# A change to a kernel

A Trainium2 kernel in raw Bass. Each change is traced through the code before it is run; then its result is given, and at the end why.

## The inputs

The reference program's inputs, by name, type and shape:

~~~text
x: float32 [128, 32, 256]
ctx_1024: float32 [128, 257, 256]
L0_xattn_Wq: float32 [256, 256]
L0_xattn_bq: float32 [256]
L0_xattn_Wk: float32 [256, 256]
L0_xattn_bk: float32 [256]
L0_xattn_Wv: float32 [256, 256]
L0_xattn_bv: float32 [256]
L0_attn_Wq: float32 [128, 256]
L0_attn_bq: float32 [128]
L0_attn_Wk: float32 [128, 256]
L0_attn_bk: float32 [128]
L0_attn_Wv: float32 [128, 256]
L0_attn_bv: float32 [128]
L0_attn_Wo: float32 [256, 128]
L0_attn_bo: float32 [256]
L0_ffn_w1: float32 [1024, 256]
L0_ffn_w2: float32 [256, 1024]
L1_xattn_wq: float32 [16, 16, 16]
L1_xattn_bq: float32 [16, 16]
L1_xattn_wk: float32 [16, 16, 16]
L1_xattn_bk: float32 [16, 16]
L1_xattn_wv: float32 [16, 16, 16]
L1_xattn_bv: float32 [16, 16]
L1_xattn_wo: float32 [256, 256]
L1_xattn_bo: float32 [256]
L1_attn_Wq: float32 [256, 256]
L1_attn_bq: float32 [256]
L1_attn_Wk: float32 [256, 256]
L1_attn_bk: float32 [256]
L1_attn_Wv: float32 [256, 256]
L1_attn_bv: float32 [256]
L1_ffn_router_w: float32 [8, 256]
L1_ffn_w1: float32 [8, 256, 1024]
L1_ffn_w2: float32 [8, 1024, 256]
~~~

## The kernel

This version passes the check below. Parts that the changes do not touch are left out, as marked.

~~~python
from contextlib import ExitStack
import numpy as np
import concourse.bass as bass
from concourse import mybir
F32 = mybir.dt.float32
BF16 = mybir.dt.bfloat16
U32 = mybir.dt.uint32
I32 = mybir.dt.int32
ALU = mybir.AluOpType
ACT = mybir.ActivationFunctionType
AX = mybir.AxisListType.X
P = 128
# ... lines 13 to 44 left out
    def at(self, r, k):
        return r * self.per + k
def most_blocks(tokens):
    return (tokens * TOPK + EXP * (P - 1)) // P
def build(nc, t_in, out):
    tiles = t_in["x"].shape[0]
# ... lines 51 to 58 left out
    with top:
# ... lines 60 to 67 left out
        const, at = {}, 0
# ... lines 69 to 73 left out
        zero = keep("zero", [P, D])
# ... lines 75 to 85 left out
        with main:
            loop = main.enter_context(ExitStack())
            closing = stack_phase(nc, first, t_in, const, logits, ps, constants, consts_loaded, zero, contexts, w2, w2_in, table, table_in, tab_i, places, places_in, rt,
# ... lines 89 to 103 left out
    def at(self, tile, name):
        return tile * len(self.names) + self.names.index(name) + 1
# ... lines 106 to 116 left out
def W(eng, s, t, k):
    eng.wait_ge(s.handle, s.at(t, k))
class Routing:
    def __init__(self, sb, sem, tiles):
        self.tiles = tiles
# ... lines 122 to 152 left out
def count_on_tensor(nc, pe, r, const, g, b, total):
    mm = nc.tensor.matmul
# ... lines 155 to 157 left out
    if total:
        mm(b[:, P:P + TOPK * EXP], const["ones"][:], r.run[:, n, :], start=True, stop=True).then_inc(r.total_ps, 1)
    mm(b[:, 0:n * TOPK * EXP], const["before"][:], r.hot_f[:, 0:n, :].rearrange("p t e -> p (t e)"), start=True, stop=False)
    mm(b[:, 0:n * TOPK * EXP], const["ones"][:], r.run[:, 0:n, :].rearrange("p t e -> p (t e)"), start=False, stop=True).then_inc(r.where_ps, 1)
# ... lines 162 to 385 left out
def stack_phase(nc, first, t_in, const, logits, ps, constants, consts_loaded, zero, contexts, w2, w2_in, table, table_in, tab_i, places, places_in, rt,
# ... lines 387 to 416 left out
    def small(part, name, width=1):
        return sb(f"{part}_{name}", [P, width])
# ... lines 419 to 444 left out
    x1, x2 = [[sb(f"{n}_{q}", [P, D]) for q in (0, 1)] for n in ("x1", "x2")]
    xb3_both, x5_both, xn5_both = [sb(n, [P, 2, D]) for n in ("x3_bias", "x5", "x5_norm")]
    xb3, x5, xn5 = [[both[:, q, :] for q in (0, 1)] for both in (xb3_both, x5_both, xn5_both)]
# ... lines 448 to 500 left out
    dve_s = {n: Steps(sem("vector_" + n), v) for n, v in {
# ... lines 502 to 506 left out
        "self1": ["q", "masked", "max", "turned", "probsT", "inv", "x5"],
# ... lines 508 to 518 left out
    v1_ps, o1_ok = unit_sig("x1_values_in_psum"), unit_sig("x1_last_key_added")
# ... lines 520 to 535 left out
    def bank(n):
        return ps[:, n, :]
    B = {"ff_hidden_T": 6, "ro_logits": 4, "s0_scores": 5, "c0_scores": 7, "V0": 5, "ff_down": 6, "rw": 7, "c0_probs_T": 5, "s0_values":
         4, "s0_out": 4, "q1_norm_T": 7, "c0_values": 5, "V1": 6, "q1_q": 7, "s1_norm_T": 4, "c0_att_T": 5, "ro_norm_T": 6, "c0_out": 5, "ff_in_T": 7,
         "s1_q": 4, "ff_up0": 6, "ff_up1": 7, "V2": 6, "V3": 5, "s1_v_scores": 7, "c0_norm_T": 6, "s0_norm_T": 5, "c0_q": 6,
         "s0_qkv": 5, "s1_values": 7, "s1_out": 4}
    def W(eng, s, r, k):
        eng.wait_ge(s.handle, s.at(r, k))
# ... lines 544 to 559 left out
    def at(t, step, *unit):
        name = step.__name__
        left = CLOSING.get(name, int(name in ("unit_own", "unit_inverse", "unit_scaled", "unit_turned") and unit[0] >= 2))
        if 0 <= t < tiles - left:
            step(t, *unit)
    SLOTS = range(-AHEAD, tiles + BEHIND)
    def tensor_steps(pe):
        mm = nc.tensor.matmul
        tr = nc.tensor.transpose
        def product(out, pairs):
            for n, (a, b) in enumerate(pairs):
                t = mm(out, a, b, start=n == 0, stop=n == len(pairs) - 1)
# ... lines 572 to 576 left out
        def route_counts(t):
            g = group_at(t, 2)
            if g is not None:
                W_bank(pe, (t + 4, (act_s["cross0"], "probs")), (t - 1, (dve_s["self1"], "x5")), (t - 2, (dve_s["self1"], "x5")))
                count_on_tensor(nc, pe, rt, const, g, bank(B["rw"]), g == IN_FIRST - 1)
            if t == TABLE_AT:
                W_bank(pe, (t + 4, (act_s["cross0"], "probs")), (t - 1, (dve_s["self1"], "x5")), (t - 2, (dve_s["self1"], "x5")))
# ... lines 584 to 604 left out
        def s1_v_scores(t):
            W(pe, dve_s["self1"], t, "q")
            W_counts(t)
            W_bank(pe, (t + 3, (act_s["ffn"], "gelu1")), (t + 2, (act_s["query1"], "q")), (t - 1, (dve_s["self1"], "x5")))
            product(bank(B["s1_v_scores"])[:, 0:D], [(xnT["self1"][:, k, :], full["a1_Wv"][:, k, :]) for k in range(H)])
            for k in range(H):
                for b in range(NB):
                    i = mm(bank(B["s1_v_scores"])[b * S:(b + 1) * S, D:D + S], q1T[:, k, b * S:(b + 1) * S], xnT["self1"][:, k, b * S:(b + 1) * S], start=k == 0, stop=k == H - 1)
            i.then_inc(pe_s["self1"].handle, 1)
        def s1_values(t):
            W(pe, dve_s["self1"], t, "probsT")
            mm(bank(B["s1_values"])[:, 0:D], probT["self1"][:, 0, :], val["self1"][:], start=True, stop=True).then_inc(pe_s["self1"].handle, 1)
        def ro_norm_T(t):
            W(pe, norm_s["router"], t, "norm")
            W_bank(pe, (t + 3, (o1_ok, 2)), (t + 2, (o1_ok, 3)), (t - 1, (act_s["router"], "normT")))
# ... lines 620 to 627 left out
    def vector_steps(dve):
# ... lines 629 to 644 left out
        def unit_own(t, u):
# ... lines 646 to 650 left out
            v_.tensor_tensor(own[q][:], bank(B[f"V{u}"])[:, 0:OWN1], lastv[q][:], ALU.add).then_inc(o1_ok.handle, 1)
        def unit_inverse(t, u):
            before = unit_before(t, u, 2)
            W(dve, o1_ok, t, u + 1)
# ... lines 655 to 683 left out
        def s1_x5(t):
# ... lines 685 to 689 left out
            v_.scalar_tensor_tensor(x5[q][:], bank(B["s1_values"])[:, 0:D], rinv["self1"][:], xb["self1"][:], ALU.mult, ALU.add).then_inc(dve_s["self1"].handle, 1)
        def ro_moments(t):
            W(dve, dve_s["self1"], t, "x5")
            moments("router", t, x5[t % 2][:])
        def ro_norm(t):
            dve.wait_ge(n_saved[t % 2], (t - t % 2) * 8 + 16)
            normalise("router", t, x5[t % 2][:], xn5[t % 2][:])
# ... lines 697 to 715 left out
    def gpsimd_steps(pool):
# ... lines 717 to 726 left out
        def s1_bias(t):
            W(pool, dve_s["self1_in"], t, "x")
            W_if(pool, t - 1, dve_s["self1"], "x5")
# ... lines 730 to 732 left out
        def unit_scaled(t, u):
# ... lines 734 to 737 left out
            W(pool, o1_ok, t, u + 1)
# ... lines 739 to 741 left out
    def sync_steps(sp):
        def save_x(t):
            W(sp, dve_s["self1"], t, "x5")
            sp.dma_start(out[t], x5[t % 2][:]).then_inc(x_saved[t % 2], 16)
# ... lines 746 to 748 left out
        def load_w2(t):
            W(sp, o1_ok, t, NB)
# ... lines 751 to 757 left out
    with nc.Block() as block:
        @block.sync
        def _(sp):
# ... lines 761 to 780 left out
            def next_batch(t, b):
                if t + RING < tiles:
                    W(sp, o1_ok, t, b + 1)
# ... lines 784 to 823 left out
            sp.dma_start(out[tiles], zero[:]).then_inc(zeroed, 16)
            sp.dma_start(xnorm[tiles], zero[:]).then_inc(zeroed, 16)
# ... lines 826 to 834 left out
        def _(pe):
            mm = nc.tensor.matmul
            tr = nc.tensor.transpose
            pe.wait_ge(zero_ok, 1)
            def keep_busy(n):
                for _ in range(n):
                    mm(ps[:, 3, 0:D], zero[:, 0:P], zero[:], start=True, stop=True)
            keep_busy(10)
            pe.wait_ge(fold_in, 48)
            for h in range(H):
                for k in range(H):
                    mm(ps[:, h, 0:D], setup_w["x0_Wq_T"][:, k, h * P:(h + 1) * P], setup_w["x0_Wk_T"][:, k, :], start=k == 0, stop=k == H - 1)
            for h in range(H):
                for k in range(H):
                    t = mm(ps[:, 5, h:h + 1], setup_w["x0_Wk_T"][:, k, h * P:(h + 1) * P], cols["x0_bq"][:, k:k + 1], start=k == 0, stop=k == H - 1)
# ... lines 850 to 853 left out
            def setup_scales():
                pe.wait_ge(su_q, 3)
                mm(ps[:, 2, 2 * D - 2:2 * D], const["ones"][:], fw_abs[:], start=True, stop=True).then_inc(su_mm, 1)
            def setup_folds():
                pe.wait_ge(setup_in, 16 * NS)
                for h in range(H):
                    for k in range(H):
                        mm(ps[:, h, D:2 * D], setup_w["a1_Wq_T"][:, k, h * P:(h + 1) * P], setup_w["a1_Wk_T"][:, k, :], start=k == 0, stop=k == H - 1)
                for h in range(H):
                    mm(ps[:, 2, h * P:(h + 1) * P], bd["x1_wq"][:, h, :], bd["x1_wk"][:, h, :], start=True, stop=True)
                for j in (0, 1):
                    for h in range(H):
                        mm(ps[h * HS:(h + 1) * HS, 3, j * D:(j + 1) * D], bd["x1_wv"][:, h, j * OWN:(j + 1) * OWN], setup_w["x1_woT"][:, h, :], start=True, stop=True)
                for h in range(H):
                    mm(ps[:, 0, h:1 + h], bd["x1_wk"][:, h, :], cols["x1_bq"][:, h:h + 1], start=True, stop=True)
                for h in range(H):
                    for k in range(H):
                        mm(ps[:, 0, 8 + h:9 + h], setup_w["a1_Wk_T"][:, k, h * P:(h + 1) * P], cols["a1_bq"][:, k:k + 1], start=k == 0, stop=k == H - 1)
                pe.wait_ge(su_cp, 1)
                for k in range(H):
                    t = mm(ps[:, 1, 0:D], bv_rep[:, k, :], setup_w["x1_woT"][:, k, :], start=k == 0, stop=k == H - 1)
                t.then_inc(su_mm, 1)
            product, product_in_halves, route_counts, W_counts, s1_out, s1_norm_T, s1_q, s1_v_scores, s1_values, ro_norm_T, ro_logits = tensor_steps(pe)
            def c0_norm_T(t):
                W(pe, norm_s["cross0"], t, "norm")
                W_bank(pe, (t - 4, (o1_ok, 3)), (t - 2, (act_s["ffn"], "gelu0")), (t - 1, (act_s["cross0"], "q")))
# ... lines 880 to 882 left out
            def c0_q(t):
# ... lines 884 to 886 left out
                for h in range(H):
                    i = product(bank(B["c0_q"])[:, h * P:(h + 1) * P], [(x0_A[:, k, h * P:(h + 1) * P], xnT["cross0"][:, k, :]) for k in range(H)])
                i.then_inc(pe_s["cross0"].handle, 1)
            def c0_scores(t):
# ... lines 891 to 895 left out
                W_bank(pe, (t - 5, (dve_s["self1"], "x5")), (t - 2, (act_s["ffn"], "gelu1")), (t - 1, (act_s["cross0"], "probs")))
                pe.wait_ge(c_in[m], (t - m) // RING * C_IN + C_FIRST)
                for k in range(H):
                    for b in range(NB):
                        i = mm(bank(B["c0_scores"])[b * S:(b + 1) * S, 0:KEYS], qT["cross0"][:, k, b * S:(b + 1) * S], cT[m][:, b, k, :], start=k == 0, stop=k == H - 1)
# ... lines 901 to 903 left out
            def c0_probs_T(t):
# ... lines 905 to 907 left out
                W_bank(pe, (t - 3, (o1_ok, 1)), (t - 1, (dve_s["self0"], "masked")))
# ... lines 909 to 911 left out
            def c0_values(t):
# ... lines 913 to 915 left out
                for k in range(KT):
                    for b in range(NB):
                        i = mm(bank(B["c0_values"])[b * S:(b + 1) * S, 0:D], probT["cross0"][:, k, b * S:(b + 1) * S], cn_heads[t % RING][:, b, k, :, 0:DH], start=k == 0, stop=k == KT - 1)
# ... lines 919 to 933 left out
            def s0_norm_T(t):
                W(pe, norm_s["self0"], t, "norm")
                W_bank(pe, (t - 3, (o1_ok, 4)))
# ... lines 937 to 939 left out
            def s0_qkv(t):
# ... lines 941 to 943 left out
                b = bank(B["s0_qkv"])
# ... lines 945 to 947 left out
            def s0_scores(t):
                W(pe, act_s["self0"], t, "qkv")
                for b in range(NB):
                    i = mm(bank(B["s0_scores"])[b * S:(b + 1) * S, 0:S], qT["self0"][:, 0, b * S:(b + 1) * S], kT[:, 0, b * S:(b + 1) * S], start=True, stop=True)
                i.then_inc(pe_s["self0"].handle, 1)
            def s0_values(t):
                W(pe, dve_s["self0"], t, "probsT")
                W_bank(pe, (t - 6, (dve_s["router"], "logits")), (t - 3, (dve_s["self1_in"], "x")), (t - 1, (dve_s["self0"], "x")))
                mm(bank(B["s0_values"])[:, 0:P], val["self0"][:, 0:HD], probT["self0"][:, 0, :], start=True, stop=True).then_inc(pe_s["self0"].handle, 1)
            def s0_out(t):
                W(pe, act_s["self0"], t, "attT")
                mm(bank(B["s0_out"])[:, 0:D], attT["self0"][:, 0, :], a0_woT[:], start=True, stop=True).then_inc(pe_s["self0"].handle, 1)
            def ff_in_T(t):
                W(pe, dve_s["ffn_in"], t, "quant")
                W_counts(t - 3)
                W_bank(pe, (t - 1, (act_s["query1"], "q")), (t + 1, (act_s["cross0"], "probs")))
                dst = bank(B["ff_in_T"]).bitcast(BF16)
                for h in range(H):
                    i = tr(dst[:, h * P:(h + 1) * P], xq[:, h * P:(h + 1) * P], identb[:])
                i.then_inc(pe_s["ffn_in"].handle, 1)
            def ff_up0(t):
                if t == 0:
                    pe.wait_ge(su_q, SU_Q)
                W(pe, act_s["ffn_in"], t, "inT")
                W_bank(pe, (t - 5, (act_s["router"], "normT")), (t - 2, (o1_ok, 2)), (t - 1, (dve_s["ffn"], "x")), (t + 1, (act_s["cross0"], "q")))
                product(bank(B["ff_up0"]), [(xqT[:, k, :], fw[0][:, k, 0:FF // 2]) for k in range(H)]).then_inc(pe_s["ffn"].handle, 1)
            def ff_up1(t):
                product(bank(B["ff_up1"]), [(xqT[:, k, :], fw[0][:, k, FF // 2:FF]) for k in range(H)]).then_inc(pe_s["ffn"].handle, 1)
            def ff_hidden_T(t):
                W(pe, dve_s["ffn"], t, "quant")
                W_bank(pe, (t + 2, (act_s["cross0"], "q")), (t - 2, (o1_ok, 3)))
                dst = bank(B["ff_hidden_T"]).bitcast(BF16)
                for k in range(FK):
                    i = tr(dst[:, k * P:(k + 1) * P], hq[:, k * P:(k + 1) * P], identb[:])
                i.then_inc(pe_s["ffn"].handle, 1)
            def ff_down(t):
                W(pe, act_s["ffn"], t, "hiddenT")
                product(bank(B["ff_down"])[:, 0:D], [(hqT[:, k, :], fw[1][:, k, :]) for k in range(FK)]).then_inc(pe_s["ffn"].handle, 1)
            def q1_norm_T(t):
                W(pe, norm_s["query1"], t, "norm")
                W_counts(t - 2)
                W_bank(pe, (t + 2, (act_s["cross0"], "probs")), (t - 3, (dve_s["self1"], "x5")))
                for h in range(H):
                    i = tr(bank(B["q1_norm_T"])[:, h * P:(h + 1) * P], xn["query1"][:, h * P:(h + 1) * P], ident[:])
                i.then_inc(pe_s["query1"].handle, 1)
            def q1_q(t):
                if t == 0:
                    pe.wait_ge(su_cp, SU_CP)
                W(pe, act_s["query1"], t, "normT")
                for h in range(H):
                    i = mm(bank(B["q1_q"])[:, h * P:(h + 1) * P], x1_B[:, h, :], xnT["query1"][:, h, :], start=True, stop=True)
                i.then_inc(pe_s["query1"].handle, 1)
            def unit_scores(t, u):
                if u == 0:
                    W(pe, blocks_s, t, "blocks")
                last = unit_before(t, u, 1)
                W_if(pe, last[0], t1_ok, 2 * last[1] + 2)
                for r in range(RG):
                    for h in range(H):
                        i = mm(ps[h * HS:(h + 1) * HS, r, 0:KEYS], qblk[t % 2][r * GD:(r + 1) * GD, h, u, :, :].rearrange("p e q -> p (e q)"),
                               cT[t % RING][r * GD:(r + 1) * GD, u, h, :], start=True, stop=True)
                i.then_inc(s1_ps.handle, 1)
            def unit_probs_T(t, u, j):
                W(pe, e1_ok, t, RG * u + 2 * j + 2)
                for r in (2 * j, 2 * j + 1):
                    for n in range(KT):
                        i = tr(ps[:, r, n * P:(n + 1) * P], p1[u % 2][:, r, n * P:(n + 1) * P], ident[:])
                i.then_inc(t1_ps.handle, 1)
            def values_of(t, u, b):
                W(pe, t1_ok, t, 2 * u + 2)
                for r in range(RG):
                    for n in range(KT):
                        for head in range(H * HG):
                            column = head // HG * (P // DH) + r * HG + head % HG
                            rows_of = slice(head * S, (head + 1) * S)
                            i = mm(b[rows_of, r * DH1:(r + 1) * DH1], p1T[u % 2][:, r, n, rows_of], cn_heads[t % RING][:, u, n, column, :], start=n == 0, stop=n == KT - 1)
                i.then_inc(v1_ps.handle, 1)
            def unit_values(t, u):
                if u == 0:
                    W_bank(pe, (t + 2, (dve_s["self0"], "masked")), (t - 1, (o1_ok, 4)))
                if u == 1:
                    W_bank(pe, (t + 1, (dve_s["ffn"], "x")), (t - 1, (o1_ok, 3)))
                if u == 2:
                    W_bank(pe, (t + 2, (act_s["ffn"], "gelu0")), (t - 3, (act_s["router"], "normT")))
# ... lines 1032 to 1037 stand in the diff
                at(s - 4, ro_logits)
# ... lines 1039 to 1055 stand in the diff
                at(s + 3, c0_att_T)
                at(s - 3, ro_norm_T)
                at(s, unit_probs_T, 3, 0)
                at(s, unit_probs_T, 3, 1)
                at(s + 3, c0_out)
                at(s + 2, ff_in_T)
                at(s - 1, s1_q)
                at(s + 2, ff_up0)
# ... lines 1064 to 1078 stand in the diff
            for s in SLOTS:
                slot(s)
        @block.scalar
        def _(act):
            A = nc.scalar.activation
            nc.scalar.dma_start(fw_raw[0].rearrange("p (h f) -> p h f", h=H), t_in["f1"].rearrange("(h p) f -> p h f", p=P)).then_inc(fw_in, 16)
            nc.scalar.dma_start(fw_raw[1].rearrange("p (k d) -> p k d", k=FK), t_in["f2"].rearrange("(k p) d -> p k d", p=P)).then_inc(fw_in, 16)
            for n in COLS:
                nc.scalar.dma_start(cols[n][:], t_in[n]).then_inc(setup_in, 16)
            for n in SETUP[2:]:
                nc.scalar.dma_start(setup_w[n], t_in[n].rearrange("(h p) d -> p h d", p=P)).then_inc(setup_in, 16)
            for n, buf in bd.items():
                nc.scalar.dma_start(buf, t_in[n]).then_inc(setup_in, 16)
            act.wait_ge(su_first, FIRST)
            def c0_norm_T(t):
                W(act, pe_s["cross0"], t, "normT")
                A(xnT["cross0"][:], halves(bank(B["c0_norm_T"])), ACT.Copy).then_inc(act_s["cross0"].handle, 1)
            def c0_q(t):
                W(act, pe_s["cross0"], t, "q")
                for h in range(H):
                    i = A(qT["cross0"][:, h, :], halves(bank(B["c0_q"]))[:, h, :], ACT.Identity, bias=x0_c[:, h:h + 1])
                i.then_inc(act_s["cross0"].handle, 1)
            def c0_probs(t):
                W(act, dve_s["cross0"], t, "max")
                A(prob["cross0"][:], bank(B["c0_scores"])[:, 0:KEYS], ACT.Exp, bias=nmax["cross0"][:], accum_out=rsum["cross0"][:]).then_inc(act_s["cross0"].handle, 1)
            def c0_probs_T(t):
                W(act, pe_s["cross0"], t, "probsT")
                A(probT["cross0"][:], halves(bank(B["c0_probs_T"])), ACT.Copy).then_inc(act_s["cross0"].handle, 1)
            def c0_att_T(t):
                W(act, pe_s["cross0"], t, "attT")
                A(attT["cross0"][:], halves(bank(B["c0_att_T"])), ACT.Copy).then_inc(act_s["cross0"].handle, 1)
            def s0_norm_T(t):
                W(act, pe_s["self0"], t, "normT")
                A(xnT["self0"][:], halves(bank(B["s0_norm_T"])), ACT.Copy).then_inc(act_s["self0"].handle, 1)
            def s0_qkv(t):
                if t == 0:
                    act.wait_ge(wload, 16 * NW)
                W(act, pe_s["self0"], t, "qkv")
                b = bank(B["s0_qkv"])
                A(qT["self0"][:, 0, :], b[:, 0:P], ACT.Identity, bias=a0_col["a0_bq"][:])
                A(kT[:, 0, :], b[:, P:2 * P], ACT.Identity, bias=a0_col["a0_bk"][:])
                A(val["self0"][:, 0:HD], b[:, 2 * P:3 * P], ACT.Copy).then_inc(act_s["self0"].handle, 1)
            def s0_probs(t):
                W(act, dve_s["self0"], t, "max")
                A(prob["self0"][:], masked["self0"][:], ACT.Exp, bias=nmax["self0"][:], accum_out=rsum["self0"][:]).then_inc(act_s["self0"].handle, 1)
            def s0_values(t):
                W(act, pe_s["self0"], t, "values")
                A(attT["self0"][:, 0, :], bank(B["s0_values"])[:, 0:P], ACT.Identity, bias=a0_col["a0_bv"][:]).then_inc(act_s["self0"].handle, 1)
            def ff_in_T(t):
                W(act, pe_s["ffn_in"], t, "inT")
                A(xqT[:].rearrange("p h t -> p (h t)"), bank(B["ff_in_T"]).bitcast(BF16)[:, 0:H * P], ACT.Copy).then_inc(act_s["ffn_in"].handle, 1)
            def ff_gelu0(t):
                W(act, pe_s["ffn"], t, "up0")
                W(act, dve_s["ffn_in"], t, "dequant")
                A(hid[:, 0:FF // 2], bank(B["ff_up0"]), ACT.Gelu, scale=dq[:, 0:1]).then_inc(act_s["ffn"].handle, 1)
            def ff_gelu1(t):
                W(act, pe_s["ffn"], t, "up1")
                A(hid[:, FF // 2:FF], bank(B["ff_up1"]), ACT.Gelu, scale=dq[:, 0:1]).then_inc(act_s["ffn"].handle, 1)
            def exp_table(t):
                A(exp_ready[:], const["row"][:], ACT.Exp, scale=0.0)
            def ff_hidden_T(t):
                W(act, pe_s["ffn"], t, "hiddenT")
                A(hqT[:].rearrange("p k t -> p (k t)"), bank(B["ff_hidden_T"]).bitcast(BF16), ACT.Copy).then_inc(act_s["ffn"].handle, 1)
            def q1_norm_T(t):
                W(act, pe_s["query1"], t, "normT")
                A(xnT["query1"][:], halves(bank(B["q1_norm_T"])), ACT.Copy).then_inc(act_s["query1"].handle, 1)
            def q1_q(t):
                if t == 0:
                    act.wait_ge(su_cp, SU_CP)
                W(act, pe_s["query1"], t, "q")
                for h in range(H):
                    i = A(qT["query1"][:, h, :], halves(bank(B["q1_q"]))[:, h, :], ACT.Identity, bias=x1_c[:, h:h + 1])
                i.then_inc(act_s["query1"].handle, 1)
            def unit_probs(t, u, r):
                if r == 0:
                    last = unit_before(t, u, 2)
                    W_if(act, last[0], lv_ok, last[1] + 1)
# ... lines 1156 to 1168 left out
            def slot(s):
# ... lines 1170 to 1204 left out
                at(s + 3, c0_q)
# ... lines 1206 to 1209 left out
                at(s + 2, s0_qkv)
# ... lines 1211 to 1217 left out
        def _(pool):
            tt = nc.gpsimd.tensor_tensor
            nc.gpsimd.memset(zero[:], 0.0).then_inc(zero_ok, 1)
# ... lines 1221 to 1225 left out
            inverse_std, plus_bias, s1_rstd, s1_bias, ro_rstd, unit_scaled = gpsimd_steps(pool)
            def c0_rstd(t):
                inverse_std("cross0", t)
            def c0_bias(t):
                m = t % RING
                pool.wait_ge(x_in[m], (t - m) * (32 // RING) + 32)
                W_if(pool, t - 1, dve_s["cross0"], "x")
                plus_bias("cross0", xb["cross0"], xin[m], "x0_bv")
            def s0_rstd(t):
                inverse_std("self0", t)
            def s0_bias(t):
                if t == 0:
                    pool.wait_ge(wload, 16 * NW)
                W(pool, dve_s["cross0"], t, "x")
                W_if(pool, t - 1, dve_s["self0"], "x")
                plus_bias("self0", xb["self0"], x1[t % 2], "a0_bo")
            def ff_rstd(t):
                inverse_std("ffn_in", t)
            def q1_rstd(t):
                inverse_std("query1", t)
            def q1_bias(t):
                if t == 0:
                    pool.wait_ge(su_cp, SU_CP)
                W(pool, dve_s["ffn"], t, "x")
                plus_bias("query1", xb3[t % 2], x3, "x1_bo")
            def q1_blocks(t):
                W(pool, act_s["query1"], t, "q")
                for h in range(H):
                    i = tt(qblk[t % 2][:, h], qT["query1"][:, h, :].rearrange("p (b q) -> p b q", b=NB).unsqueeze(2).broadcast_to([P, NB, HG, S]),
                           const["head_of_dim"][:].unsqueeze(1).unsqueeze(3).broadcast_to([P, NB, HG, S]), ALU.mult)
                i.then_inc(blocks_s.handle, 1)
            def unit_last(t, u):
                last = unit_before(t, u, 2)
                W_if(pool, last[0], o1_ok, last[1] + 1)
                W(pool, e1_ok, t, RG * u + RG)
                tt(lastv[u % 2][:].rearrange("p (r d) -> p r d", r=RG), lastk[t % RING][:, u, :].rearrange("p (r d) -> p r d", r=RG),
                   p1[u % 2][:, :, KEYS - 1:KEYS].broadcast_to([P, RG, DH1]), ALU.mult).then_inc(lv_ok.handle, 1)
            pool.sem_inc(waits_carried, 1)
            def write_entry(t, k):
                g = [n for n, (first, _) in enumerate(GROUPS) if first <= t][-1]
                if (t, k) == (0, 0):
                    pool.wait_ge(entries_in, 16)
                    pool.wait_ge(table_ok, 16)
                if t == GROUPS[g][0] and k == 0:
                    W(pool, routed, g, "place")
                    pool.wait_ge(waits_carried, g + 1)
                    tt(rt.waiting[:], const["row"][:], const["row"][:], ALU.add).then_inc(waits_carried, 1)
                    pool.wait_ge(waits_carried, g + 2)
                nc.gpsimd.indirect_dma_start(table, bass.IndirectOffsetOnAxis(ap=place[:, t, k:k + 1], axis=0), entries[:, t, k, :], None).then_inc(table_in, 16)
            def scatter_behind(s, t_values, u_values):
                for t in tiles_scattered(s, u_values == 0):
                    W_if(pool, t_values, v1_ps, u_values + 1)
                    for k in range(TOPK):
                        write_entry(t, k)
            def first_gather(u):
                W(pool, first.from_ok, u, 1)
                pool.wait_ge(waits_carried, IN_FIRST + 1 + u)
                tt(rt.waiting[:], const["row"][:], const["row"][:], ALU.add).then_inc(waits_carried, 1)
                pool.wait_ge(waits_carried, IN_FIRST + 2 + u)
                nc.gpsimd.indirect_dma_start(first.xe[u][:], None, xnorm[0:IN_FIRST * GROUP].rearrange("t p d -> (t p) d"),
                                             bass.IndirectOffsetOnAxis(ap=first.from_ix[u][:], axis=0)).then_inc(first.xe_in[u], 16)
            def slot(s):
                at(s + 1, unit_scaled, 1)
                at(s + 2, q1_blocks)
                at(s + 1, unit_last, 3)
                at(s + 4, s0_rstd)
                at(s + 4, s0_bias)
                at(s + 1, unit_scaled, 2)
                at(s + 1, unit_scaled, 3)
                scatter_behind(s, s + 1, 3)
                at(s + 2, unit_last, 0)
                at(s + 2, q1_bias)
                at(s, s1_bias)
                at(s - 1, ro_rstd)
                if s == tiles - 3:
                    first_gather(0)
                at(s + 5, c0_bias)
# ... lines 1303 to 1315 stand in the diff
        def _(dve):
            v_ = nc.vector
            dve.wait_ge(su_mm, 1)
            v_.tensor_copy(x0_A[:], ps[:, 0:2, 0:D]).then_inc(su_first, 1)
            v_.tensor_copy(x0_c[:], ps[:, 5, 0:H]).then_inc(su_first, 1)
            dve.wait_ge(first_in, 32)
            v_.tensor_scalar(rows["x0_bv"][:], rows["x0_bv"][:], float(D) ** -0.5, None, ALU.mult).then_inc(su_first, 1)
            v_.tensor_scalar(full["x0_Wv"][:], full["x0_Wv"][:], float(D) ** -0.5, None, ALU.mult).then_inc(su_first, 1)
            def setup_sizes():
                dve.wait_ge(consts_loaded, 16)
                v_.tensor_copy(identb[:], ident[:]).then_inc(su_q, 1)
                dve.wait_ge(fw_in, 32)
                for n in (0, 1):
                    v_.tensor_reduce(fw_abs[:, n:n + 1], fw_raw[n], AX, ALU.add, apply_absolute_value=True).then_inc(su_q, 1)
            def setup_scales():
                dve.wait_ge(su_mm, 2)
                v_.tensor_scalar(fw_scale[:], ps[:, 2, 2 * D - 2:2 * D], 1.0 / (D * FF), EPS, ALU.mult, ALU.max).then_inc(su_q, 1)
                dve.wait_ge(su_q, 4)
                v_.reciprocal(fw_inv[:], fw_scale[:]).then_inc(su_q, 1)
                dve.wait_ge(su_q, 5)
                for n in (0, 1):
                    v_.tensor_scalar(fw_raw[n], fw_raw[n], fw_inv[:, n:n + 1], MAGIC, ALU.mult, ALU.add).then_inc(su_q, 1)
            def setup_rounded():
                dve.wait_ge(su_q, 7)
                for n in (0, 1):
                    v_.tensor_scalar(fw_raw[n], fw_raw[n], MAGIC, 1.0, ALU.subtract, ALU.min).then_inc(su_q, 1)
            def setup_bias_rows():
                dve.wait_ge(setup_in, 16 * NS)
                for h in range(H):
                    t = v_.tensor_copy(bv_rep[:, h, :], cols["x1_bv"][:, h:h + 1].to_broadcast([P, P]))
                t.then_inc(su_cp, 1)
            def setup_clipped():
                dve.wait_ge(su_q, 9)
                v_.tensor_scalar(fw[0][:].rearrange("p h f -> p (h f)"), fw_raw[0], -1.0, None, ALU.max).then_inc(su_q, 1)
                v_.tensor_scalar(fw[1][:].rearrange("p k d -> p (k d)"), fw_raw[1], -1.0, None, ALU.max).then_inc(su_q, 1)
            def setup_folds():
                dve.wait_ge(su_mm, 3)
                v_.tensor_copy(a1_A[:], ps[:, 0:2, D:2 * D]).then_inc(su_cp, 1)
                v_.tensor_copy(x1_B[:], halves(ps[:, 2, :])).then_inc(su_cp, 1)
                v_.tensor_copy(x1_W[:], ps[:, 3, :].rearrange("p (j d) -> p j d", j=2)).then_inc(su_cp, 1)
                v_.tensor_copy(x1_c[:], ps[:, 0, 0:H]).then_inc(su_cp, 1)
                v_.tensor_copy(a1_c[:], ps[:, 0, 8:8 + H]).then_inc(su_cp, 1)
                dve.wait_ge(wload, 16 * NW)
                v_.tensor_tensor(rows["x1_bo"][:], ps[:, 1, 0:D], rows["x1_bo"][:], ALU.add).then_inc(su_cp, 1)
            for q in (0, 1):
                dve.sem_inc(x_saved[q], 16)
                dve.sem_inc(n_saved[q], 16)
            moments, normalise, masked_max, inverse_sum, unit_own, unit_inverse, unit_turned, s1_x, s1_moments, s1_norm, s1_qT, s1_masked, in_blocks, s1_turned, s1_inv, s1_x5, ro_moments, ro_norm, ro_logits = vector_steps(dve)
            def c0_moments(t):
                m = t % RING
                dve.wait_ge(x_in[m], (t - m) * (32 // RING) + 32)
                moments("cross0", t, xin[m][:])
            def c0_norm(t):
                normalise("cross0", t, xin[t % RING][:], xn["cross0"][:])
                if t == 0:
                    setup_sizes()
            def c0_max(t):
                W(dve, pe_s["cross0"], t, "scores")
                v_.tensor_reduce(nmax["cross0"][:], bank(B["c0_scores"])[:, 0:KEYS], AX, ALU.max, negate=True).then_inc(dve_s["cross0"].handle, 1)
            def c0_inv(t):
                inverse_sum("cross0", t)
                if t == 0:
                    setup_scales()
            def c0_att(t):
                W(dve, pe_s["cross0"], t, "values")
                v_.scalar_tensor_tensor(att[:], lastq[t % RING][:], prob["cross0"][:, KEYS - 1:KEYS], bank(B["c0_values"])[:, 0:D], ALU.mult, ALU.add).then_inc(dve_s["cross0"].handle, 1)
                if t == 0:
                    setup_rounded()
            def c0_x(t):
                W(dve, pe_s["cross0"], t, "out")
                W(dve, bias_s["cross0"], t, "x_bias")
                W(dve, dve_s["cross0"], t, "inv")
                v_.scalar_tensor_tensor(x1[t % 2][:], bank(B["c0_out"])[:, 0:D], rinv["cross0"][:], xb["cross0"][:], ALU.mult, ALU.add).then_inc(dve_s["cross0"].handle, 1)
                if t == 0:
                    setup_bias_rows()
            def s0_moments(t):
                W(dve, dve_s["cross0"], t, "x")
# ... lines 1393 to 1432 left out
                if t == 0:
                    dve.wait_ge(su_q, SU_Q)
                W(dve, norm_s["ffn_in"], t, "norm")
                row_scale("ffn_in", t, 0, xn["ffn_in"])
                quantise("ffn_in", t, 0, xn["ffn_in"], xr, xq)
            def ff_hidden_scale(t):
                W(dve, act_s["ffn"], t, "gelu1")
                row_scale("ffn", t, 1, hid)
            def ff_quantise_hidden(t):
                quantise("ffn", t, 1, hid, hid, hq)
            def ff_x(t):
                W(dve, pe_s["ffn"], t, "down")
                W(dve, dve_s["ffn"], t, "dequant")
                W_if(dve, t - 1, bias_s["query1"], "x_bias")
                v_.scalar_tensor_tensor(x3[:], bank(B["ff_down"])[:, 0:D], dq[:, 1:2], x2[t % 2][:], ALU.mult, ALU.add).then_inc(dve_s["ffn"].handle, 1)
            def q1_moments(t):
                W(dve, dve_s["ffn"], t, "x")
                moments("query1", t, x3[:])
            def q1_norm(t):
                normalise("query1", t, x3[:], xn["query1"][:])
            def unit_max(t, u, j):
                if j == 0:
                    W(dve, s1_ps, t, u + 1)
                v_.tensor_reduce(nmax1[u % 2][:, 2 * j:2 * j + 2], ps[:, 2 * j:2 * j + 2, 0:KEYS], AX, ALU.max, negate=True).then_inc(m1_ok.handle, 1)
            RoutingOnVector(nc, dve, rt, const, cap, None).clear()
            rv = RoutingOnVector(nc, dve, rt, const, cap, lambda g: bank(B["rw"]), dve_s["router"])
            first_table = rv.block_table(0, 0, IN_FIRST * GROUP)
            def routing(s, j):
                first_turn = [rv.best, rv.shifted, rv.first_key, rv.first_top, rv.first_hot, rv.rest, rv.second, rv.second_key]
                second_turn = [rv.second_rank, rv.second_top, rv.second_hot, rv.run_0, rv.run_1, rv.run_2, rv.run_3, None]
                third_turn = [rv.sum, rv.share, rv.where, rv.second_share, rv.held, rv.kept, rv.both, rv.gate]
                fourth_turn = [rv.both_columns, rv.address, rv.address_sum, rv.whole, rv.column, rv.column_f, rv.place, None]
                for turn, steps in enumerate((first_turn, second_turn, third_turn, fourth_turn)):
                    g = group_at(s, turn)
                    if g is not None and steps[j]:
                        if steps[j] == rv.where and g == IN_FIRST - 1:
                            next(first_table)
                        steps[j](g, *GROUPS[g])
                        if steps[j] == rv.where:
                            rv.carry(g, *GROUPS[g])
                if (s, j) > (TOTAL_AT, 2) and (s, j) < (TABLE_AT, 2):
                    next(first_table, None)
                if (s, j) == (TABLE_AT, 2):
                    rv.rows(0, bank(B["rw"]), tab_i[0])
            def first_from(u):
                if u == 0:
                    dve.wait_ge(places_in[0], 16)
                column = dve.value_load(tab_i[0][0:1, bass.ds(u + P, 1)], min_val=0, max_val=EXP * tiles)
                v_.tensor_copy(first.from_ix[u][:], places[0][:, column, 0:1]).then_inc(first.from_ok.handle, 1)
            def slot(s):
                at(s, unit_own, 0)
                at(s + 1, ff_x)
                at(s, unit_inverse, 0)
                at(s + 1, q1_moments)
                routing(s - 1, 2)
                at(s + 3, c0_inv)
                at(s - 1, s1_norm)
                at(s, unit_turned, 0)
                at(s + 1, q1_norm)
                at(s + 2, s0_x)
                at(s, unit_max, 3, 0)
                at(s + 2, ff_moments)
                at(s, unit_max, 3, 1)
                at(s + 3, c0_att)
                at(s, unit_own, 1)
                at(s + 2, ff_norm)
                at(s, unit_inverse, 1)
                routing(s - 1, 3)
                at(s + 2, ff_quantise_in)
                at(s + 4, c0_norm)
                at(s + 3, c0_x)
                routing(s - 1, 4)
                at(s + 3, s0_moments)
                at(s + 5, c0_moments)
                at(s, unit_turned, 1)
                at(s - 1, s1_qT)
                at(s + 3, s0_norm)
# ... lines 1510 to 1519 stand in the diff
                    first_from(0)
                    first_from(1)
                at(s + 2, ff_quantise_hidden)
                at(s + 1, unit_max, 1, 0)
                at(s, unit_turned, 3)
                at(s - 1, s1_turned)
                routing(s - 1, 5)
                at(s + 1, unit_max, 1, 1)
                at(s - 1, s1_inv)
                routing(s - 1, 6)
                at(s - 2, ro_norm)
                at(s - 1, s1_x5)
                routing(s - 1, 7)
                routing(s, 0)
                at(s, s1_x)
                at(s, s1_moments)
                at(s - 1, ro_moments)
                at(s - 3, ro_logits)
                routing(s, 1)
                at(s + 3, s0_masked)
                at(s + 1, unit_max, 2, 0)
                at(s + 1, unit_max, 2, 1)
                at(s + 4, c0_max)
                at(s + 3, s0_scaled)
            for s in SLOTS:
                slot(s)
    return sync_steps, tensor_steps, scalar_steps, gpsimd_steps, vector_steps
def expert_phase(nc, first, closing, t_in, const, ps, xnorm, table, table_in, places, places_in, tab_i, rt, w2, w2_in, out, tiles, blocks, cap, sem, sig, sb):
    ident = const["ident"]
    w1 = [first.w1, sb("w1_block1", [P, H, FF])]
    exp_table = sb("exp_table", [P, 1])
    hold = sb("rt_hold", [P, 1])
    gate_of = [sb(f"gate_of{b}", [P, 1]) for b in (0, 1)]
    from_ix, xe, w1_in, xe_in, from_ok = first.from_ix, first.xe, first.w1_in, first.xe_in, first.from_ok
    to_ix = [sb(f"to_ix{b}", [P, 1], U32) for b in (0, 1)]
    xeT = [sb(f"xeT{b}", [P, H, P]) for b in (0, 1)]
    heT = [sb(f"heT{b}", [P, FK, P]) for b in (0, 1)]
    ye = [sb(f"ye{b}", [P, D]) for b in (0, 1)]
    gate_ok = sig("block_gates_staged", 1)
    carried = sem("waits_carried")
    ye_out = [sem(f"block_out{b}") for b in (0, 1)]
    xeT_ps, xeT_ok, up_ps, heT_ok = sig("block_xT_in_psum", 1), sig("block_xT_ready", 1), sig("block_upT_in_psum", 2), sig("block_hiddenT", 2)
    y_ps, ye_ok = sig("block_y_in_psum", 1), sig("block_y", 1)
    LAST = len(rt.GROUPS) - 1
    LATE = tiles - IN_FIRST * GROUP
    first_n = whole_blocks(IN_FIRST * GROUP)
    STARTED = 3
    EARLY = LATE + STARTED + 1
    one = (EARLY, EARLY + (first_n - 3 - EARLY) // 2 * 2)
    two_from = (first_n + 2) // 2 * 2
    two = (two_from, two_from + (blocks - 3 - two_from) // 2 * 2)
    late_counts = ps[:, 4, :]
    sync_steps, tensor_steps, scalar_steps, gpsimd_steps, vector_steps = closing
    def round_of(u, n):
        return n if n is not None else int(u >= first_n)
    def skewed(eng, block_work, u0=STARTED):
        for u in range(u0, EARLY):
            block_work(u, u % 2)
        with eng.Fori(one[0] // 2, one[1] // 2) as i:
            for b in (0, 1):
                block_work(i * 2 + b, b, 0)
        for u in range(one[1], two[0]):
            block_work(u, u % 2)
        with eng.Fori(two[0] // 2, two[1] // 2) as i:
            for b in (0, 1):
                block_work(i * 2 + b, b, 1)
        for u in range(two[1], blocks):
            block_work(u, u % 2)
    def is_at(u, *at):
        return isinstance(u, int) and u in at
    def reaches(u, ahead):
        return not isinstance(u, int) or u + ahead < blocks
    with nc.Block() as block:
        @block.vector
        def _(dve):
            v_ = nc.vector
            rv = RoutingOnVector(nc, dve, rt, const, cap, lambda g: late_counts)
# ... lines 1597 to 1615 left out
            def late_choice(g):
                for step in (rv.best, rv.shifted, rv.first_key, rv.first_top, rv.first_hot, rv.rest, rv.second, rv.second_key,
                             rv.second_rank, rv.second_top, rv.second_hot, rv.run_0, rv.run_1, rv.run_2, rv.run_3):
                    step(g, *rt.GROUPS[g])
            def late_places(g):
                if g == LAST:
                    next(second_table)
                for step in (rv.sum, rv.share, rv.where, rv.second_share, rv.held, rv.kept, rv.both, rv.gate,
                             rv.both_columns, rv.address, rv.address_sum, rv.whole, rv.column, rv.column_f, rv.place):
                    step(g, *rt.GROUPS[g])
                    if step == rv.where and g < LAST:
# ... lines 1627 to 1630 left out
            def block_copies(u, b, n=None):
# ... lines 1632 to 1646 left out
                if is_at(u, 10, 11):
                    for _ in range(10):
# ... lines 1649 to 1697 left out
        def _(pe):
            mm = nc.tensor.matmul
# ... lines 1700 to 1705 left out
            def down_part(u, b, e, lo, hi):
# ... lines 1707 to 1710 left out
                for k in range(lo, hi):
                    t = mm(ps[:, 3, 0:D], heT[b][:, k, :], w2[:, e, k, :], start=k == 0, stop=k == FK - 1)
                if hi == FK:
                    t.then_inc(y_ps.handle, 1)
            def up_part(u, b, lo, hi):
# ... lines 1716 to 1720 left out
                for f in range(lo, hi):
                    half, at = f // (FK // 2), f % (FK // 2) * P
                    for k in range(H):
                        t = mm(ps[:, half, at:at + P], w1[b][:, k, f * P:(f + 1) * P], xeT[b][:, k, :], start=k == 0, stop=k == H - 1)
# ... lines 1725 to 1782 left out
        def _(act):
# ... lines 1784 to 1811 left out
        def _(pool):
# ... lines 1813 to 1893 left out
        def _(sp):
# ... lines 1895 to 1948 left out
    B = a["x"].shape[0]
    tiles = B // NB
# ... lines 1951 to 2000 left out
~~~

## The check

Each version is built for the chip and then run in the instruction-level simulator with its race detector on. The run must end, and the outputs must be finite and agree with the reference within bounds. A version can fail by a data race, a semaphore race, a deadlock, NaN or inf, wrong values, a read of memory that it has not written, or a refusal by the build. The simulator fills memory that was never written with NaN and refuses most reads of bytes that still belong to an earlier tile.

## Change 1, to the kernel above

~~~diff
--- before.py
+++ after.py
@@ -1032,6 +1032,11 @@
                 if u == 3:
                     W_bank(pe, (t + 3, (dve_s["cross0"], "x")), (t, (o1_ok, 1)))
                 values_of(t, u, bank(B[f"V{u}"]))
+            def fill(s, step, n, b, ok, t, k):
+                if step >= tiles > s and (ok != o1_ok or s + 1 < tiles or k < 3 or t < s):
+                    W(pe, ok, t, k)
+                    for _ in range(n):
+                        mm(bank(b)[:, 0:P], zero[:, 0:P], zero[:, 0:P], start=True, stop=True)
             def slot(s):
                 at(s, unit_probs_T, 1, 1)
                 at(s + 1, ff_hidden_T)
@@ -1039,17 +1044,21 @@
                 at(s + 2, s0_scores)
                 at(s, unit_scores, 2)
                 at(s + 3, c0_scores)
+                fill(s, s + 3, 4, B["c0_scores"], dve_s["self1"], s - 2, "x5")
                 at(s, unit_values, 0)
                 at(s + 1, ff_down)
+                fill(s, s + 1, 4, B["ff_down"], o1_ok, s - 1, 3)
                 at(s, unit_probs_T, 2, 0)
                 route_counts(s - 1)
                 at(s + 3, c0_probs_T)
                 at(s + 2, s0_values)
                 at(s, unit_probs_T, 2, 1)
                 at(s + 2, s0_out)
+                fill(s, s + 2, 3, B["c0_values"], o1_ok, s, 1)
                 at(s, unit_scores, 3)
                 at(s + 1, q1_norm_T)
                 at(s + 3, c0_values)
+                fill(s, s + 3, 4, B["c0_values"], o1_ok, s, 1)
                 at(s, unit_values, 1)
                 at(s + 1, q1_q)
                 at(s - 1, s1_norm_T)
@@ -1064,15 +1073,17 @@
                 at(s + 2, ff_up1)
                 at(s + 1, unit_scores, 0)
                 at(s, unit_values, 2)
+                at(s, unit_values, 3)
                 at(s - 1, s1_v_scores)
                 at(s + 4, c0_norm_T)
-                at(s, unit_values, 3)
                 at(s + 1, unit_probs_T, 0, 0)
                 at(s + 3, s0_norm_T)
                 at(s + 1, unit_probs_T, 0, 1)
                 at(s + 4, c0_q)
+                fill(s, s + 4, 4, B["c0_q"], o1_ok, s, 3)
                 at(s + 1, unit_scores, 1)
                 at(s + 3, s0_qkv)
+                fill(s, s + 3, 6, B["s0_qkv"], o1_ok, s, 4)
                 at(s, s1_out)
                 at(s - 1, s1_values)
                 at(s + 1, unit_probs_T, 1, 0)
@@ -1303,13 +1314,13 @@
                 at(s + 2, unit_last, 1)
                 at(s + 1, s1_rstd)
                 at(s + 2, unit_scaled, 0)
-                scatter_behind(s, s + 2, 0)
                 if s == tiles - 3:
                     first_gather(1)
                 at(s + 3, q1_rstd)
                 at(s + 6, c0_rstd)
                 at(s + 4, ff_rstd)
                 at(s + 2, unit_last, 2)
+                scatter_behind(s, s + 2, 0)
             for s in SLOTS:
                 slot(s)
         @block.vector
@@ -1510,10 +1521,10 @@
                 at(s + 1, unit_max, 0, 0)
                 at(s + 1, unit_max, 0, 1)
                 at(s, unit_own, 2)
-                at(s + 2, ff_hidden_scale)
                 at(s, unit_own, 3)
                 at(s, unit_inverse, 2)
                 at(s, unit_inverse, 3)
+                at(s + 2, ff_hidden_scale)
                 at(s, unit_turned, 2)
                 at(s - 1, s1_masked)
                 if s == tiles - 2:
~~~

### Trace

1. Hunks in order.
 - `fill(...)` is new: matmuls of `zero[:, 0:P]` into `bank(b)[:, 0:P]`, after one wait.
 - The tensor slot gets six fills: bank 7 (wait self1 x5 of s-2), bank 6 (o1_ok s-1,3), bank 5 twice (o1_ok s,1), bank 6 (o1_ok s,3) and bank 5 (o1_ok s,4).
 - `unit_values, 3` (bank 5) moves ahead of `s1_v_scores` (bank 7) and `c0_norm_T` (bank 6).
 - Pool: `scatter_behind(s, s + 2, 0)` moves behind `first_gather(1)`, three rstd steps and `unit_last, 2`.
 - Vector: `ff_hidden_scale(s+2)` moves behind own 3 and inverses 2 and 3.

2. Operands. `zero` is [P, D], and `keep_busy` already multiplies it after `pe.wait_ge(zero_ok, 1)`. The output is 128 fp32 columns, 512 bytes of one 2 KiB bank. The product is legal and finite.

3. When fills run: `step >= tiles > s`. With tiles = N the bank 7 fill runs at s = N-3, N-2, N-1. Bank 6 behind `ff_down` runs at N-1 only, through `t < s`. The `s0_out` fill runs at N-2 and N-1, the `c0_values` fill from N-3. The `c0_q` fill runs at N-4 to N-2 and the `s0_qkv` fill at N-3 and N-2; at N-1 both have k >= 3 and t = s, so they are skipped.

4. Bank 7, s = N-3. Does one wait cover all readers? The last product there is `s1_values(s-2)` in slot s-1, read by x5(s-2), which is awaited. Earlier readers: gelu1(s+1) and q(s) are in the `W_bank` of `s1_v_scores(s-2)`. Probs(s+2) is in that of `q1_norm_T(s)`, and counts are taken by `W_counts`. All lie earlier on the tensor queue. At N-1 gelu1(N) does not exist. Closed.

5. Could that fill erase routing counts still wanted? `route_counts(s-1)` comes after it in the slot, and `s1_v_scores(s-1)` calls `W_counts(t)` before the next slot's fill. No fill of bank 7 stands between them.

6. Bank 6. At N-1, after the absent `ff_down`, the last data is V2 of N-2, read by own 2, which is o1_ok(N-2,3). `ro_norm_T(s-4)` was read before V2 by its normT wait. For the `c0_q` fill, V2 of s is the last data, since `c0_norm_T(s+4)` is absent whenever the fill runs; o1_ok(s,3) covers it and, by count, own 1.

7. Bank 5. After `unit_values(s,0)` the reader is own 0, which is o1_ok(s,1). At N-3 `s0_scores(N-1)` was read through the masked wait in unit 0, and `c0_probs_T(N)` is absent. The last fill follows V3, whose reader is own 3, o1_ok(s,4); `s0_norm_T(s+3)` is absent then. No unread result is hit.

8. Fills carry no increment. Later readers wait on a later tensor product, and the Trainium skill states that matmuls complete in program order. Every later product starts its group with `start=True`, so cleared bits do no harm.

9. Do fill waits close a cycle? At s = N-2 the tensor queue waits for own 3 before `s1_out(s)` and `s1_values(s-1)`. Vector work ahead of own 3 includes `unit_max(s+1,0,*)`, needing `unit_scores(s+1,0)`, already issued. `s1_qT(s-1)` needs `s1_q(s-1)`, issued too. s1_masked and s1_x5 come after own 3. `unit_last(s,3)` sits in pool slot s-1 and needs only o1_ok(s,2). No cycle.

10. V3 moved: it waits for c0 x(s+3) or, when tile s+3 does not exist, o1_ok(s,1), and for t1_ok(s,8). Its transposes 3,0 and 3,1 precede it. The scalar copies' place in the slot is left out, so a scalar step waiting on `s1_v_scores` ahead of those copies cannot be excluded; no printed line shows one.

11. `ff_hidden_scale(s+2)` still precedes `ff_quantise_hidden(s+2)`. Its `dq[:, 1:2]` for s+2 comes after `ff_x(s+1)` read the old one. Own 3 needs V3, now issued earlier, and nothing V3 visibly waits for uses the hidden scale.

12. Pool. Does the delayed scatter starve `first_from`? In slot N-3 it already stood behind `first_gather(0)`, which waits for `from_ok`, so those entries are not what it needs. In slot N-4 it now follows `unit_last(N-2,2)`, needing o1_ok(N-2,1) from the start of vector slot N-2, ahead of `first_from`. `first_gather(0)` waits for IN_FIRST+1 on `waits_carried`, so all first groups have begun; crossing `first_gather(1)` leaves the values in sequence.

13. Weighing: the riskiest new access is the bank 7 fill, closed by the x5 wait plus the `W_bank` of `s1_v_scores`. The residual risk is a deadlock through the unseen scalar order around V3. The forecast is a pass.

Verdict before the run: it passes the check (chance of passing: 80 in 100).

### Result

The version passed the check.

## Why change 1 passed

A near version deadlocked:

~~~text
DeadlockException: Deadlock detected!
simulate(): machine quiescent with 40 timeline(s) still parked — deadlock:
  core 0 I-11921: parked on SemWait { wait: SyncWait { sync_type: semaphore, id: 196, ant_name: Some("x1_last_key_added"), wait_mode: sem_ge_imm, wait_value: Some(127), wait_reg: None }, receive_overhead_ns: 29 }
  core 0 I-22906: parked on SemWait { wait: SyncWait { sync_type: semaphore, id: 97, ant_name: Some("barrier_Pool_Activation_PE_DVE_SP_release"), wait_mode: sem_ge_imm, wait_value: Some(1), wait_reg: None }, receive_overhead_ns: 4 }
[cut]
~~~

From that version to this one:

~~~diff
--- before.py
+++ after.py
@@ -1034,5 +1034,5 @@
                 values_of(t, u, bank(B[f"V{u}"]))
             def fill(s, step, n, b, ok, t, k):
-                if step >= tiles > s:
+                if step >= tiles > s and (ok != o1_ok or s + 1 < tiles or k < 3 or t < s):
                     W(pe, ok, t, k)
                     for _ in range(n):
~~~

It holds because the last-tile fills never wait for work deferred past the phase. `at` sets `left` to 1 for `unit_own` when `unit[0] >= 2`, and runs a step only if `t < tiles - left`. The first phase therefore never runs own 2 or own 3 of the last tile. The steps are returned to `expert_phase` as `closing`, so they likely run behind the block barrier.

`fill(s, s + 4, 4, B["c0_q"], o1_ok, s, 3)` at s = tiles-1 would wait for exactly that own 2. In the added clause `ok != o1_ok`, `s + 1 < tiles`, `k < 3` and `t < s` are all false there, so the fill is skipped. The `s0_qkv` fill with k = 4 is skipped likewise.

The near version has only `step >= tiles > s`. Its message shows I-11921 parked on "x1_last_key_added" for 127. With four increments a tile that is 4 × 31 + 3, the third increment of tile 31. I-22906 is parked on the barrier release. Likely the tensor queue waits for a vector step behind a barrier that the tensor queue never reaches. The message does not name the engine of either instruction. The rule comes from the code.

On a chip. No chip run of this version is shown, and a pass in the simulator leaves that open.

The trace in hindsight. The forecast was right. Step 3 decided it: it correctly lists the `c0_q` and `s0_qkv` fills as skipped at N-1. One detail is false: step 9 says that `unit_last(s,3)` needs only o1_ok(s,2), while the code also makes it wait with `W(pool, e1_ok, t, RG * u + RG)`; the passing run shows that this wait closes no cycle in the simulator. The gap is that step 3 quotes the guard's condition but not why the skip is needed, and step 9 tests the cycle only at N-2, so the deferral of own 2 and own 3 in `at` is never named. At N-1 the remaining `o1_ok` fills wait for own 0 of N-1 and own 2 of N-2, and `at` keeps both in this phase. Step 10 rested on the left-out scalar order; the passing run settles that doubt for the simulator, as it does the pool order of step 12.

To carry over. When a wait is added in the last slots of a pipelined phase, check at the final tile that the step which increments its semaphore still runs before the phase's barrier, including any guard that defers that step.
